# Threshold search of the expert-choice router: counting moved from accumulator outputs on the Vector engine to bf16 matmuls, with a new split of the tokens between Vector and Scalar engines

A Trainium2 kernel in raw Bass, reviewed for correctness before it was run.

## The reference

~~~python
import numpy as np
import jax
import jax.numpy as jnp
def _softmax(x, axis=-1):
    return jax.nn.softmax(x, axis=axis)
def _gelu(x):
    return jax.nn.gelu(x, approximate=True)
def _silu(x):
    return jax.nn.silu(x)
def _sigmoid(x):
    return jax.nn.sigmoid(x)
def _layernorm(x, axis=-1, eps=1e-05):
    m = jnp.mean(x, axis=axis, keepdims=True)
    v = jnp.var(x, axis=axis, keepdims=True)
    return (x - m) / jnp.sqrt(v + eps)
def _scatter_add(tgt, idx, src, axis=0):
    return tgt.at[idx].add(src)
def _segment_sum(src, seg, n):
    return jax.ops.segment_sum(src, seg, n)
kernel_name = 'mk_lm_tower_d2_tok_ids512_r4_522131'
def setup_inputs(seed: int=0):
    np.random.seed(seed)
    _w = jnp.asarray
    def _rec_inputs():
        import jax
        import jax.numpy as jnp
        _rk = jax.random.key(seed)
        x = jax.random.randint(jax.random.fold_in(_rk, 1), (64, 256), 0, 8000, jnp.int32)
        return x
    x = _rec_inputs()
    def _L0_tok_setup():
        import jax, jax.numpy as jnp
        import numpy as np
        VOCAB = 8000
        DIM = 128
        PAD_IDX = 0
        key = jax.random.key(seed)
        k_tok, k_w = jax.random.split(key)
        tensor = jax.random.randint(k_tok, (16, 512), 0, VOCAB, dtype=jnp.int64)
        weight = jax.random.normal(k_w, (VOCAB, DIM), dtype=jnp.float32)
        weight = weight.at[PAD_IDX].set(0.0)
        return {'tensor': tensor, 'weight': weight}
    _L0_tok_all = _L0_tok_setup()
    _L0_tok_in = {k: v for k, v in _L0_tok_all.items() if k in ('weight',)}
    del _L0_tok_all
    def _L0_attn_setup():
        import jax, jax.numpy as jnp
        import numpy as np
        DIM = 128
        HEADS = 8
        def _reference_tuple_inner(x, Wqkv, temperature, Wproj, bproj):
            B, N, C = x.shape
            H = temperature.shape[0]
            D = C // H
            qkv = (x @ Wqkv.T).reshape(B, N, 3, H, D).transpose(2, 0, 3, 1, 4)
            q, k, v = (qkv[0], qkv[1], qkv[2])
            q = jax.nn.relu(q)
            k = jax.nn.relu(k)
            ksum = k.sum(axis=2)
            denom = jnp.clip(jnp.einsum('bhnd,bhd->bhn', q, ksum), 100.0)[..., None]
            attn = jnp.einsum('bhnd,bhne->bhde', k, v) * temperature
            attn1 = jnp.einsum('bhnd,bhde->bhne', q, attn)
            out = attn1 / denom
            y = out.transpose(0, 2, 1, 3).reshape(B, N, C) @ Wproj.T + bproj
            return (y, attn1)
        key = jax.random.key(seed)
        k1, k2, k3, k4 = jax.random.split(key, 4)
        head_dim = DIM // HEADS
        scale = head_dim ** (-0.5)
        x = jax.random.normal(k1, (4, 1024, DIM), dtype=jnp.float32)
        Wqkv = jax.random.normal(k2, (3 * DIM, DIM), dtype=jnp.float32) * DIM ** (-0.5)
        temperature = jnp.ones((HEADS, 1, 1), dtype=jnp.float32) * scale
        Wproj = jax.random.normal(k3, (DIM, DIM), dtype=jnp.float32) * DIM ** (-0.5)
        bproj = jnp.zeros((DIM,), dtype=jnp.float32)
        return {'x': x, 'Wqkv': Wqkv, 'temperature': temperature, 'Wproj': Wproj, 'bproj': bproj}
    _L0_attn_all = _L0_attn_setup()
    _L0_attn_in = {k: v for k, v in _L0_attn_all.items() if k in ('Wqkv', 'temperature', 'Wproj', 'bproj')}
    del _L0_attn_all
    def _L0_ffn_setup():
        import jax, jax.numpy as jnp
        import numpy as np
        NUM_EXPERTS = 32
        GROUP_SIZE = 4
        NUM_GROUPS = NUM_EXPERTS // GROUP_SIZE
        C_CAP = 1.0
        key = jax.random.key(seed)
        ks = jax.random.split(key, 5)
        B, S, H = (16, 512, 128)
        D_FF = int(H * 4 * (2.0 / 3.0))
        x = jax.random.normal(ks[0], (B, S, H), dtype=jnp.float32)
        W_router = jax.random.normal(ks[1], (H, NUM_EXPERTS), dtype=jnp.float32) * (1.0 / np.sqrt(H))
        b_router = jnp.zeros((NUM_EXPERTS,), dtype=jnp.float32)
        W_up = jax.random.normal(ks[2], (NUM_GROUPS, H, D_FF), dtype=jnp.float32) * (1.0 / np.sqrt(H))
        b_up = jnp.zeros((NUM_GROUPS, D_FF), dtype=jnp.float32)
        W_down = jax.random.normal(ks[3], (NUM_EXPERTS, D_FF, H), dtype=jnp.float32) * (1.0 / np.sqrt(D_FF))
        b_down = jnp.zeros((NUM_EXPERTS, H), dtype=jnp.float32)
        return {'x': x, 'W_router': W_router, 'b_router': b_router, 'W_up': W_up, 'b_up': b_up, 'W_down': W_down, 'b_down': b_down}
    _L0_ffn_all = _L0_ffn_setup()
    _L0_ffn_in = {k: v for k, v in _L0_ffn_all.items() if k in ('W_router', 'b_router', 'W_up', 'b_up', 'W_down', 'b_down')}
    del _L0_ffn_all
    def _L1_attn_setup():
        import math
        import jax, jax.numpy as jnp
        import numpy as np
        key = jax.random.key(seed)
        ks = jax.random.split(key, 6)
        b, t, e, h = (4, 256, 128, 8)
        x = jax.random.normal(ks[0], (b, t, e), dtype=jnp.float32)
        s = 0.02
        Wq = jax.random.normal(ks[1], (e, e * h), dtype=jnp.float32) * s
        Wk = jax.random.normal(ks[2], (e, e * h), dtype=jnp.float32) * s
        Wv = jax.random.normal(ks[3], (e, e * h), dtype=jnp.float32) * s
        Wo = jax.random.normal(ks[4], (e * h, e), dtype=jnp.float32) * s
        bo = jnp.zeros((e,), dtype=jnp.float32)
        return {'x': x, 'Wq': Wq, 'Wk': Wk, 'Wv': Wv, 'Wo': Wo, 'bo': bo}
    _L1_attn_all = _L1_attn_setup()
    _L1_attn_in = {k: v for k, v in _L1_attn_all.items() if k in ('Wq', 'Wk', 'Wv', 'Wo', 'bo')}
    del _L1_attn_all
    def _L1_ffn_setup():
        import jax, jax.numpy as jnp
        import numpy as np
        B, S, H, E, K = (8, 1024, 128, 8, 2)
        key = jax.random.key(seed)
        ks = jax.random.split(key, 7)
        s_h = 1.0 / np.sqrt(H)
        s_2h = 1.0 / np.sqrt(2 * H)
        return {'x': jax.random.normal(ks[0], (B, S, H), dtype=jnp.float32), 'gate_w': jax.random.uniform(ks[1], (H, E), minval=-s_h, maxval=s_h, dtype=jnp.float32), 'gate_b': jax.random.uniform(ks[2], (E,), minval=-s_h, maxval=s_h, dtype=jnp.float32), 'w1': jax.random.uniform(ks[3], (E, H, 2 * H), minval=-s_h, maxval=s_h, dtype=jnp.float32), 'b1': jax.random.uniform(ks[4], (E, 2 * H), minval=-s_h, maxval=s_h, dtype=jnp.float32), 'w2': jax.random.uniform(ks[5], (E, 2 * H, H), minval=-s_2h, maxval=s_2h, dtype=jnp.float32), 'b2': jax.random.uniform(ks[6], (E, H), minval=-s_2h, maxval=s_2h, dtype=jnp.float32)}
    _L1_ffn_all = _L1_ffn_setup()
    _L1_ffn_in = {k: v for k, v in _L1_ffn_all.items() if k in ('gate_w', 'gate_b', 'w1', 'b1', 'w2', 'b2')}
    del _L1_ffn_all
    return {'x': x, 'L0_tok_weight': _L0_tok_in['weight'], 'L0_attn_Wqkv': _L0_attn_in['Wqkv'], 'L0_attn_temperature': _L0_attn_in['temperature'], 'L0_attn_Wproj': _L0_attn_in['Wproj'], 'L0_attn_bproj': _L0_attn_in['bproj'], 'L0_ffn_W_router': _L0_ffn_in['W_router'], 'L0_ffn_b_router': _L0_ffn_in['b_router'], 'L0_ffn_W_up': _L0_ffn_in['W_up'], 'L0_ffn_b_up': _L0_ffn_in['b_up'], 'L0_ffn_W_down': _L0_ffn_in['W_down'], 'L0_ffn_b_down': _L0_ffn_in['b_down'], 'L1_attn_Wq': _L1_attn_in['Wq'], 'L1_attn_Wk': _L1_attn_in['Wk'], 'L1_attn_Wv': _L1_attn_in['Wv'], 'L1_attn_Wo': _L1_attn_in['Wo'], 'L1_attn_bo': _L1_attn_in['bo'], 'L1_ffn_gate_w': _L1_ffn_in['gate_w'], 'L1_ffn_gate_b': _L1_ffn_in['gate_b'], 'L1_ffn_w1': _L1_ffn_in['w1'], 'L1_ffn_b1': _L1_ffn_in['b1'], 'L1_ffn_w2': _L1_ffn_in['w2'], 'L1_ffn_b2': _L1_ffn_in['b2']}
def reference(x, L0_tok_weight, L0_attn_Wqkv, L0_attn_temperature, L0_attn_Wproj, L0_attn_bproj, L0_ffn_W_router, L0_ffn_b_router, L0_ffn_W_up, L0_ffn_b_up, L0_ffn_W_down, L0_ffn_b_down, L1_attn_Wq, L1_attn_Wk, L1_attn_Wv, L1_attn_Wo, L1_attn_bo, L1_ffn_gate_w, L1_ffn_gate_b, L1_ffn_w1, L1_ffn_b1, L1_ffn_w2, L1_ffn_b2):
    import jax
    import jax.numpy as jnp
    def _L0_tok_ref(tensor, weight):
        import jax, jax.numpy as jnp
        import numpy as np
        VOCAB = 8000
        DIM = 128
        PAD_IDX = 0
        return jnp.take(weight, tensor, axis=0)
    def _L0_attn_ref(x, Wqkv, temperature, Wproj, bproj):
        import jax, jax.numpy as jnp
        import numpy as np
        DIM = 128
        HEADS = 8
        def _reference_tuple_inner(x, Wqkv, temperature, Wproj, bproj):
            B, N, C = x.shape
            H = temperature.shape[0]
            D = C // H
            qkv = (x @ Wqkv.T).reshape(B, N, 3, H, D).transpose(2, 0, 3, 1, 4)
            q, k, v = (qkv[0], qkv[1], qkv[2])
            q = jax.nn.relu(q)
            k = jax.nn.relu(k)
            ksum = k.sum(axis=2)
            denom = jnp.clip(jnp.einsum('bhnd,bhd->bhn', q, ksum), 100.0)[..., None]
            attn = jnp.einsum('bhnd,bhne->bhde', k, v) * temperature
            attn1 = jnp.einsum('bhnd,bhde->bhne', q, attn)
            out = attn1 / denom
            y = out.transpose(0, 2, 1, 3).reshape(B, N, C) @ Wproj.T + bproj
            return (y, attn1)
        return _reference_tuple_inner(x, Wqkv, temperature, Wproj, bproj)[0]
    def _L0_ffn_ref(x, W_router, b_router, W_up, b_up, W_down, b_down):
        import jax, jax.numpy as jnp
        import numpy as np
        NUM_EXPERTS = 32
        GROUP_SIZE = 4
        NUM_GROUPS = NUM_EXPERTS // GROUP_SIZE
        C_CAP = 1.0
        B, S, H = x.shape
        bs = B * S
        E = NUM_EXPERTS
        k = min(int(bs * C_CAP) // E, bs)
        xf = x.reshape(bs, H)
        h = xf @ W_router + b_router
        Sm = jax.nn.softmax(h, axis=-1)
        G_ek, idx_ek = jax.lax.top_k(Sm.T, k)
        tokens = xf[idx_ek]
        D_FF = W_up.shape[-1]
        tok_g = tokens.reshape(NUM_GROUPS, GROUP_SIZE, k, H)
        up = jnp.einsum('gjkh,ghf->gjkf', tok_g, W_up) + b_up[:, None, None, :]
        act = jax.nn.silu(up).reshape(E, k, D_FF)
        Eout = jnp.einsum('ekf,efh->ekh', act, W_down) + b_down[:, None, :]
        weighted = G_ek[..., None] * Eout
        y = jnp.zeros((bs, H), dtype=x.dtype).at[idx_ek.reshape(-1)].add(weighted.reshape(-1, H))
        return y.reshape(B, S, H)
    def _L1_attn_ref(x, Wq, Wk, Wv, Wo, bo):
        import math
        import jax, jax.numpy as jnp
        import numpy as np
        b, t, e = x.shape
        h = Wq.shape[1] // e
        q = (x @ Wq).reshape(b, t, h, e).transpose(0, 2, 1, 3)
        k = (x @ Wk).reshape(b, t, h, e).transpose(0, 2, 1, 3)
        v = (x @ Wv).reshape(b, t, h, e).transpose(0, 2, 1, 3)
        q = q / math.sqrt(e)
        dot = jnp.einsum('bhqe,bhke->bhqk', q, k)
        causal = jnp.tril(jnp.ones((t, t), dtype=bool))
        dot = jnp.where(causal[None, None], dot, -jnp.inf)
        att = jax.nn.softmax(dot, axis=-1)
        out = jnp.einsum('bhqk,bhke->bhqe', att, v)
        out = out.transpose(0, 2, 1, 3).reshape(b, t, h * e)
        return out @ Wo + bo
    def _L1_ffn_ref(x, gate_w, gate_b, w1, b1, w2, b2):
        import jax, jax.numpy as jnp
        import numpy as np
        B, S, H, E, K = (8, 1024, 128, 8, 2)
        logits = jnp.einsum('bsh,he->bse', x, gate_w) + gate_b
        topk_vals, topk_idx = jax.lax.top_k(logits, K)
        topk_weights = jax.nn.softmax(topk_vals, axis=-1)
        mask = jax.nn.one_hot(topk_idx, E, dtype=topk_weights.dtype)
        weights = jnp.einsum('bske,bsk->bse', mask, topk_weights)
        h = jax.nn.relu(jnp.einsum('bsh,ehf->bsef', x, w1) + b1)
        expert_out = jnp.einsum('bsef,efh->bseh', h, w2) + b2
        return jnp.einsum('bseh,bse->bsh', expert_out, weights)
    h = _L0_tok_ref(x, L0_tok_weight)
    h = h + _L0_attn_ref(_layernorm(h, axis=-1), L0_attn_Wqkv, L0_attn_temperature, L0_attn_Wproj, L0_attn_bproj)
    h = h + _L0_ffn_ref(_layernorm(h, axis=-1), L0_ffn_W_router, L0_ffn_b_router, L0_ffn_W_up, L0_ffn_b_up, L0_ffn_W_down, L0_ffn_b_down)
    h = h + _L1_attn_ref(_layernorm(h, axis=-1), L1_attn_Wq, L1_attn_Wk, L1_attn_Wv, L1_attn_Wo, L1_attn_bo)
    h = h + _L1_ffn_ref(_layernorm(h, axis=-1), L1_ffn_gate_w, L1_ffn_gate_b, L1_ffn_w1, L1_ffn_b1, L1_ffn_w2, L1_ffn_b2)
    return h
_drawn_inputs = setup_inputs
def setup_inputs(seed=0):
    import zlib
    import numpy as np
    out = dict(_drawn_inputs(seed))
    spreads = {'L0_attn_temperature': (0.25, 0.6),
     'L0_attn_bproj': (0.0, 0.1),
     'L0_ffn_b_router': (0.0, 0.364),
     'L0_ffn_b_up': (0.0, 0.416),
     'L0_ffn_b_down': (0.0, 0.311),
     'L1_attn_bo': (0.0, 0.1)}
    factors = {'L1_attn_Wq': 8.0, 'L1_attn_Wk': 8.0, 'L1_ffn_b1': 3.947}
    for name, (base, spread) in spreads.items():
        noise = np.random.default_rng([zlib.crc32(name.encode()), seed]).standard_normal(out[name].shape)
        drawn = base * np.exp(spread * noise) if base else spread * noise
        out[name] = jnp.asarray(drawn.astype(out[name].dtype))
    for name, factor in factors.items():
        out[name] = (out[name] * factor).astype(out[name].dtype)
    return out
~~~

## The kernel before

This version passed the check below.

Parts that the change does not touch are left out, as marked.

~~~python
from contextlib import ExitStack
import concourse.bass as bass
from concourse import mybir
F32 = mybir.dt.float32
F16 = mybir.dt.float16
F32R = mybir.dt.float32r
BF16 = mybir.dt.bfloat16
U32 = mybir.dt.uint32
U16 = mybir.dt.uint16
I32 = mybir.dt.int32
ALU = mybir.AluOpType
ACT = mybir.ActivationFunctionType
AX = mybir.AxisListType
P = 128
C = 128
NTOK = 64 * 256
NT = NTOK // P
TG = 4
NG = NT // TG
EPS = 1e-5
H0, D0 = 8, 16
E0 = 32
CAP = NTOK // E0
FF = 341
FCH = (128, 128, FF - 256)
ROW = C + E0
H1 = 8
E1, F1 = 8, 256
BIG = 1e30
UT = P
PORTS = ((0, 13), (13, 21), (21, 26), (26, 32))
NK = len(PORTS)
XR, WR, YR = 11, 6, 4
REGS = [(g1 - g0) * TG * P + UT for g0, g1 in PORTS]
AREAS = [E1 * (r + UT) for r in REGS]
BASES = [sum(AREAS[:k]) for k in range(NK)]
NUNS = [2 * TG * (g1 - g0) + E1 for g0, g1 in PORTS]
UNIT0 = [sum(NUNS[:k]) for k in range(NK + 1)]
WB = F1 + 2 * C + 2 + C
XW = C + 2
NOWHERE = 1 << 20
def portion(g):
    return [k for k, (g0, g1) in enumerate(PORTS) if g0 <= g < g1][0]
def place_steps():
    steps, at = [], {}
    for k, (g0, g1) in enumerate(PORTS):
        for r in range(NUNS[k] + 2):
            unit = [UNIT0[k] + r - d if 0 <= r - d < NUNS[k] else None for d in range(3)]
            slot = (g1 + 2) * 2 * H1 + r
            if slot < NTOK // (2 * P) * H1:
                at[slot] = len(steps)
            steps.append(unit)
    return steps, at
# ... lines 54 to 63 left out
def lm_tower(nc, x, L0_tok_weight, L0_attn_Wqkv, L0_attn_temperature, L0_attn_Wproj, L0_attn_bproj,
# ... lines 65 to 67 left out
    with ExitStack() as ctx:
        def sb(name, shape, dt=F32):
            return ctx.enter_context(nc.sbuf_tensor(name, shape, dt))
        def sem(name):
            return ctx.enter_context(nc.semaphore(name))
        bank = [ctx.enter_context(nc.psum_tensor(f"bank{n}", [P, 512], F32)) for n in range(8)]
        hbuf = nc.dram_tensor("hbuf", (NTOK, C), F32).ap()
        xrow = nc.dram_tensor("xrow", (NTOK, ROW), F32).ap()
        h3buf = nc.dram_tensor("h3buf", (NTOK, C), F32).ap()
# ... lines 77 to 79 left out
        spread_rows = nc.dram_tensor("spread_rows", (sum(AREAS), XW), F32).ap()
        bundle = nc.dram_tensor("bundle", (E1, P, WB), F32).ap()
        zbuf = nc.dram_tensor("zbuf", (2 * NTOK, C), F32).ap()
# ... lines 83 to 92 left out
        temp = sb("temp", [H0, 1])
        junkf = sb("junkf", [P, CAP], I32)
        slotf = sb("slotf", [P, TG], I32)
        tilef = sb("tilef", [P, 1], I32)
# ... lines 97 to 131 left out
        lg = sb("lg", [P, 2, TG, E0])
        mx = sb("mx", [P, 2, TG])
        sm = sb("sm", [P, 2, TG])
        pg = sb("pg", [P, 2, TG, E0])
        pa = sb("pa", [P, NT, E0])
        kb = sb("kb", [P, NG * P])
        lanes = sb("lanes", [P, P])
        before = sb("before", [P, P])
        slot16 = sb("slot16", [P, CAP], F16)
        slotc = sb("slotc", [P, TG])
        junk = sb("junk", [P, NG * P], BF16)
        half16 = vo_place[:, 0:2].rearrange("p k n -> p (k n)").bitcast(U16)
        thr = sb("thr", [P, 1])
        thrh = sb("thrh", [P, 1])
        thrw = sb("thrw", [P, 2], U32)
        cand = sb("cand", [P, 1])
        keep = sb("keep", [P, 1])
        need = sb("need", [P, 1])
        cnt = sb("cnt", [P, 1])
        cnta = sb("cnta", [P, 1])
        lanesh = mtemp
        candc = sb("candc", [P, 1])
        quota = sb("quota", [P, 1])
        diag = sb("diag", [E0, 2, E0])
        tq = sb("tq", [P, 2, E0])
        pc = sb("pc", [P, E0, P])
        xb = pc[:, 0:4 * TG].rearrange("p (q j) c -> p q j c", q=4)
        sel = sb("sel", [P, 2, P])
        cum = sb("cum", [P, 2, P])
        base = sb("base", [P, 2])
        edge = sb("edge", [P, 2])
        tab = sb("tab", [P, P + 1], F16)
        from0 = sb("from0", [P, CAP], F16)
        oneh = sb("oneh", [P, CAP], F16)
        tbase = sb("tbase", [P, TG])
        cnt4 = sb("cnt4", [P, TG])
        idx = sb("idx", [P, 4, TG], U32)
        xe = sb("xe", [P, 2, TG, ROW])
        xeT = sb("xeT", [P, TG * P])
        wup = sb("wup", [P, 2, FF])
        bup_n = sb("bup_n", [8, FF])
        bupT = sb("bupT", [P, 3, 8])
        bupg = sb("bupg", [P, 3])
# ... lines 175 to 208 left out
        onesb = sb("onesb", [P, P], BF16)
        xr4s = [kb[:, o:o + 8 * XW].rearrange("p (k j c) -> p k j c", k=2, j=TG) for o in (0, 1552)]
        xT4 = kb[:, 1040:1552]
        st4 = sb("st4", [P, TG, 6])
        mv4 = sb("mv4", [P, TG, 2])
# ... lines 214 to 244 left out
        b2s = pcf[:, 3072:4096].rearrange("p (x c) -> p x c", x=E1)
        xu = kb[:, 2592:2592 + XR * XW].rearrange("p (u c) -> p u c", u=XR)
        wu = pa[:].rearrange("p j e -> p (j e)")[:, 0:WR * WB].rearrange("p (u c) -> p u c", u=WR)
        xTu = pcf[:, 0:256].rearrange("p (u t) -> p u t", u=2)
        hTu = pcf[:, 256:768].rearrange("p (u k t) -> p u k t", u=2, k=2)
        yw = pcf[:, 768:1024].rearrange("p (u c) -> p u c", u=2)
        yu = pcf[:, 1024:1536].rearrange("p (u c) -> p u c", u=YR)
        zx = junk[:].bitcast(F32).rearrange("p (q j c) -> p q j c", q=2, j=TG)
        h3x = pcf[:, 2048:3072].rearrange("p (q j c) -> p q j c", q=2, j=TG)
        res = pcf[:, 3072:4096].rearrange("p (q j c) -> p q j c", q=2, j=TG)
        with ExitStack() as early:
            def sbe(name, shape):
                return early.enter_context(nc.sbuf_tensor(name, shape, F32))
# ... lines 258 to 306 left out
        bup_ready = sem("bup_ready")
        cnt_ready = sem("cnt_ready")
        cnt_act_ready = sem("cnt_act_ready")
        cand_ready = sem("cand_ready")
        cnt_mm = sem("cnt_mm")
        find_step = sem("find_step")
        diag_ready = sem("diag_ready")
# ... lines 314 to 358 left out
        NB = NTOK // (2 * P)
        GBANK, VBANK, SBANK, TBANK, OBANK = 0, 2, (3, 4), 5, 1
        S_LAG, N_LAG, T_LAG, O_LAG = 1, 2, 3, 4
# ... lines 362 to 393 left out
        z_in = [sem(f"z_in{p}") for p in range(2)]
        res_step = sem("res_step")
        res_ready = sem("res_ready")
        out_done = [sem(f"out_done{p}") for p in range(2)]
        NU = E0 // 4
        NP = NG // 2
        STEPS, STEP_AT = place_steps()
        INSIDE = len(STEP_AT)
        PER_TABLE = 11
        def upto(c, d):
            return sum(st[d] is not None for st in STEPS[:max(c, 0)])
        def xy_bank(c):
            return bank[6] if c < INSIDE else bank[(6, 1)[(c - INSIDE) % 2]]
        def up_bank(c):
            return bank[7] if c < INSIDE else bank[(7, 5)[(c - INSIDE) % 2]]
        def free_at(c):
            return c if c <= INSIDE else c - 1
        def given(t, q):
            return 16 * len([v for v in range(t) if v % YR == q])
        HALF = NG * P // 2
        HIGH = 14
        COUNTS = HIGH + 1 + 16 + 1
        RESULT_AT = {}
        for k, (g0, g1) in enumerate(PORTS):
            ended = (g1 + 2) * 2 * H1 + NUNS[k] + 2 + 6
            for g in range(g0, g1):
                if ended + 4 * (g - g0) + 3 < NB * H1:
                    RESULT_AT[ended + 4 * (g - g0)] = g
        def rounds(eng, one):
            for w in range(2):
                one(0, w)
            for v in range(1, NP // 2 - 1):
                for w in range(2):
                    one(v, w)
            for w in range(2):
                one(NP // 2 - 1, w)
        def within(i):
            return not isinstance(i, int) or 0 <= i < NP
        block = ctx.enter_context(nc.Block())
        @block.sync
        def _(sp):
            sp.dma_start(idrow[:], x.rearrange("b (t p) -> (b t) p", p=P)).then_inc(w_in, 16)
            sp.dma_start(wqkv_n[:], L0_attn_Wqkv.rearrange("(k p) c -> p k c", p=P)).then_inc(w_in, 16)
# ... lines 437 to 478 left out
            def reload(v, last):
                for q in range(2 if last else 4):
                    e, p = 4 * v + q, q % 2
                    sp.wait_ge(dn_mm, e + 1)
                    load_up(v + q // 2, p)
                    load_down(e + 2, p)
            for v in range(0, NU - 1):
                reload(v, False)
            reload(NU - 1, True)
            def load_h2(n, p):
# ... lines 489 to 563 left out
            store_h(NB - 1)
            late = len(RESULT_AT)
            turn_result(late)
            pad_regions(NK - 1)
# ... lines 568 to 578 left out
        def _(pool):
# ... lines 580 to 589 left out
            pool.affine_select(out=head[:], in_=head[:], compare_op=ALU.is_ge, fill=0.0, base=D0 - 1,
                               pattern=[[-1, P]], channel_multiplier=D0).then_inc(consts, 1)
            pool.memset(lanes[:], 0.0).then_inc(consts2, 1)
            pool.memset(before[:], 1.0).then_inc(consts2, 1)
            pool.memset(ac[:], 1.0).then_inc(consts2, 1)
            pool.iota(junkf[:], pattern=[[1, CAP]], base=0, channel_multiplier=0).then_inc(consts2, 1)
            pool.iota(slotf[:], pattern=[[P, TG]], base=0, channel_multiplier=1).then_inc(consts2, 1)
            pool.iota(tilef[:], pattern=[[0, 1]], base=0, channel_multiplier=P).then_inc(consts2, 1)
# ... lines 598 to 689 left out
            def serve(v, last):
                for q in range(4):
# ... lines 692 to 694 left out
                    if not (first(v) and q == 0):
                        n = 2 * v + (q + 1) // 2 if q % 2 else 2 * v + q // 2
                        pool.wait_ge(added[1 - p], 64 * n)
                    give(e, p, q)
            serve(0, False)
            for v in range(1, NU - 1):
                serve(v, False)
            serve(NU - 1, True)
            for p in range(2):
# ... lines 704 to 724 left out
            def give_unit(t):
                pool.wait_ge(yu_ready, t + 1)
                pool.nop(nofuse=True)
                pool.indirect_dma_start(out=zbuf, out_offset=bass.IndirectOffsetOnAxis(
                    ap=xu[:, t % XR, C + 1:XW].bitcast(U32), axis=0), in_=yu[:, t % YR], in_offset=None,
                    bounds_check=2 * NTOK - 1, oob_is_err=False).then_inc(z_out[t % YR], 16)
            def add_rows(c):
                pool.wait_ge(z_in[c % 2], 32 * (c // 2 + 1))
# ... lines 733 to 766 left out
        def _(act):
# ... lines 768 to 774 left out
            act.activation(mtemp[:], bank[4][:, 0:P], ACT.Copy).then_inc(prep_c, 1)
            def normalise(dst, src, a):
                for j in range(TG):
                    ins = act.activation(dst[:, j, 0:C], src[:, j], ACT.Identity, bias=nm[:, a, j:j + 1], scale=rs[:, a, j:j + 1])
                return ins
            def first_norm(g, w, p):
# ... lines 781 to 793 left out
            def probs_turned(g, p):
                act.wait_ge(pT_mm, g + 1)
                act.activation(kb[:, bass.ds(g * P, P)], bank[4 * p + 3][:, 0:P], ACT.Copy).then_inc(pT_ready, 1)
            def one(v, w):
                i = 2 * v + w
# ... lines 799 to 832 left out
            for p in range(2):
                first_norm(p, 0, p)
            rounds(act, one)
            act.wait_ge(root_ready, NP + 2)
            for p in range(2):
                probs_turned(NG - 4 + p, p)
            for step in (lambda g, p: second_norm(g, p, NP - 1), second_turned, router_exp, probs_turned):
                for p in range(2):
                    step(NG - 2 + p, p)
            for k in range(0, 8, 2):
                act.wait_ge(pcT_mm, k + 1)
                act.activation(pc[:, 4 * k:4 * k + 4], bank[k][:, :].rearrange("p (e t) -> p e t", e=4), ACT.Copy).then_inc(pc_ready, 1)
            act.wait_ge(bup_mm, 1)
            act.activation(bupT[:, 0:2], bank[1][:, 0:16].rearrange("p (k u) -> p k u", k=2), ACT.Copy).then_inc(bup_ready, 1)
            act.activation(bupT[0:FCH[2], 2], bank[1][0:FCH[2], 16:24], ACT.Copy).then_inc(bup_ready, 1)
            words = kb[:].bitcast(U16)
            act.wait_ge(pT_ready, NG)
            act.activation(half16[:, HALF:2 * HALF], words[:, 2 * HALF + 1::2], ACT.Copy).then_inc(cnt_act_ready, 1)
            act.wait_ge(cnt_act_ready, 1)
            for b in range(COUNTS - 1):
                act.wait_ge(cand_ready, b + 1)
                act.activation(junk[:, HALF:2 * HALF], half16[:, HALF:2 * HALF], ACT.Sign, bias=candc[:, 0:1], scale=-1.0,
                               accum_out=cnta[:, 0:1]).then_inc(cnt_act_ready, 1)
                h, part = b // 3, b % 3
                if h < H1 and part == 1:
                    act.wait_ge(wT_mm, h + 1)
                    act.activation(wT[:], bank[2][:, 0:3 * C].rearrange("p (k c) -> p k c", k=3), ACT.Copy).then_inc(wT_ready, 1)
                if 1 <= h <= H1 and part == 0:
                    act.wait_ge(fold_mm, h)
                    act.activation(wqk[:, h - 1], bank[3][:, 0:C], ACT.Copy, scale=float(C) ** -0.5).then_inc(fold_ready, 1)
                    act.activation(wvo[:, h - 1], bank[3][:, C:2 * C], ACT.Copy).then_inc(fold_ready, 1)
                if b == 3 * H1 + 1:
                    act.wait_ge(b1_mm, 1)
                    act.activation(b1T[:].rearrange("p x k -> p k x"), bank[2][:, 0:2 * E1].rearrange("p (k x) -> p k x", k=2), ACT.Copy).then_inc(b1_ready, 1)
            act.wait_ge(bup_ready, 2)
            act.wait_ge(consts2, 10)
            def rows_turned(e):
                act.wait_ge(xeT_mm, e + 1)
                act.activation(xeT[:], bank[0][:, :], ACT.Copy).then_inc(xeT_ready, 1)
            def hidden(v, last):
                if not first(v):
                    act.wait_ge(ac_ready, 12 * v)
                act.activation(bupg[:, 0:2], bupT[:, 0:2, bass.ds(v, 1)].rearrange("p k a -> p (k a)"), ACT.Copy).then_inc(bup_ready, 1)
                act.activation(bupg[0:FCH[2], 2:3], bupT[0:FCH[2], 2, bass.ds(v, 1)], ACT.Copy).then_inc(bup_ready, 1)
                act.wait_ge(bup_ready, 4 + 2 * v)
                for q in range(4):
                    e = 4 * v + q
                    for k in range(3):
                        act.wait_ge(up_mm, 3 * e + k + 1)
                        act.activation(ac[0:FCH[k], k], bank[1 + k][0:FCH[k], :], ACT.Silu, bias=bupg[0:FCH[k], k:k + 1])\
                            .then_inc(ac_ready, 1)
                    if not (last and q == 3):
                        rows_turned(e + 1)
            rows_turned(0)
            hidden(0, False)
            for v in range(1, NU - 1):
                hidden(v, False)
            hidden(NU - 1, True)
            def turned(n, p):
# ... lines 892 to 894 left out
            def exps(u, h):
# ... lines 896 to 898 left out
                s2 = bank[SBANK[h % 2]]
                act.activation(pr[:, h % 4, 0:P], s2[:, 0:P], ACT.Exp, bias=nmax[:, h % 4, 0:1],
                               accum_out=rsum[:, h % 4, 0:1])
                act.activation(pr[:, h % 4, P:3 * P], s2[:, P:3 * P], ACT.Exp, bias=nmax[:, h % 4, 1:2],
                               accum_out=rsum[:, h % 4, 1:2]).then_inc(exp_ready, 1)
            act.wait_ge(fold_ready, 2 * H1)
            act.activation(wqk_part[0][:], wqk[:], ACT.Copy).then_inc(part_ready, 1)
# ... lines 906 to 913 left out
            def unit_step(c):
# ... lines 915 to 918 left out
                if down is not None:
                    if down >= 2:
                        act.wait_ge(yu_ready, down - 1)
                    act.activation(yw[:, down % 2], xy_bank(c)[:, P:2 * P], ACT.Copy, scale=xu[:, down % XR, C:C + 1])\
                        .then_inc(yw_ready, 1)
                if up is not None:
                    act.wait_ge(upu_mm, up + 1)
                    for k in range(2):
                        ins = act.activation(hTu[:, up % 2, k], up_bank(c)[:, k * P:(k + 1) * P], ACT.Relu,
                                             bias=wu[:, up % WR, F1 + 2 * C + k:F1 + 2 * C + k + 1])
                    ins.then_inc(hTu_ready, 1)
            def heads(i, last):
                for p in range(2):
                    n = 2 * i + p
                    for h in range(H1):
# ... lines 934 to 949 left out
                        if (p, h) == (1, 5) and there(i - 1):
                            gaps(i - 1)
            heads(0, False)
            for i in range(1, NB // 2 - 1):
                heads(i, False)
            heads(NB // 2 - 1, True)
            exps(NB * H1 - 1, H1 - 1)
            gates_turned(NG - 1)
            gaps(NG - 1)
            for c in range(INSIDE, len(STEPS)):
                unit_step(c)
        @block.vector
        def _(dve):
# ... lines 963 to 965 left out
            dve.tensor_scalar(headt[:], head[:], temp[:, 0:1], None, ALU.mult).then_inc(prep_c, 1)
            def stats(src, a, steps):
                for j in range(TG):
                    steps.done(dve.bn_stats(st[:, a, j], src[:, j]))
                steps.wait()
                dve.nop(nofuse=True)
# ... lines 972 to 974 left out
            ROOT = 13
            def inv_sqrt(k, steps, v, y, t, h):
# ... lines 977 to 982 left out
                elif k == 2:
                    ins = dve.tensor_scalar(y.bitcast(I32), t.bitcast(I32), -1.0, float(0x5F3759DF), ALU.mult, ALU.add)
                elif k == 3:
                    ins = dve.tensor_scalar(h, h, -0.5, None, ALU.mult)
                elif k % 3 == 1:
                    ins = dve.tensor_tensor(t, y, y, ALU.mult)
                elif k % 3 == 2:
                    ins = dve.tensor_tensor(t, t, h, ALU.mult)
                else:
                    ins = dve.scalar_tensor_tensor(out=y, in0=t, scalar=1.5, in1=y, op0=ALU.add, op1=ALU.mult)
                steps.done(ins)
# ... lines 994 to 1009 left out
            def router_max(g, p, steps):
# ... lines 1011 to 1013 left out
                steps.wait()
                steps.done(dve.tensor_reduce(mx[:, p], lg[:, p], AX.X, ALU.max))
                steps.wait()
                dve.tensor_tensor(lg[:, p], lg[:, p], mx[:, p].unsqueeze(2).to_broadcast([P, TG, E0]), ALU.subtract)\
                    .then_inc(lg_sub, 1)
            def router_probs(g, p, steps):
                dve.wait_ge(lg_exp, g + 1)
                steps.done(dve.tensor_reduce(sm[:, p], lg[:, p], AX.X, ALU.add))
                steps.wait()
                steps.done(dve.reciprocal(sm[:, p], sm[:, p]))
# ... lines 1024 to 1030 left out
            LN_STEPS = 2 * (TG + 1)
            BEFORE = LN_STEPS + ROOT
            ROUND0 = LN_STEPS + ROOT + 4
            ROUND = 2 * LN_STEPS + ROOT + 4 + 8
            def one(v, w):
                i = 2 * v + w
                steps = Steps(dve, dve_step, BEFORE if first(i) else BEFORE + ROUND0 + ROUND * (i - 1))
                base = steps.n
                g0, r0 = 2 * i, 2 * (i - 1)
# ... lines 1040 to 1043 left out
                if more:
                    for p in range(2):
                        first_stats(1 - w, p, 64 * (v + w + 1), steps)
                roots(0 if rear else 2, 4 if more else 2, steps, (2 * i + 2, None if isinstance(i, int) and i < 2 else 2 * i - 2))
                for p in range(2):
                    s4 = bank[4 * p + 1][:, 0:2 * (C + 1)].rearrange("p (b n) -> p b n", b=2)
# ... lines 1050 to 1084 left out
            steps = Steps(dve, dve_step)
            for p in range(2):
                first_stats(0, p, 64, steps)
            roots(2, 4, steps, None)
            assert steps.n == BEFORE
            rounds(dve, one)
            steps = Steps(dve, dve_step, BEFORE + ROUND0 + ROUND * (NP - 1) - LN_STEPS)
            for p in range(2):
                second_stats(NG - 2 + p, p, steps)
            roots(0, 2, steps, (NG, NG - 2))
            for p in range(2):
                router_max(NG - 2 + p, p, steps)
            for p in range(2):
                router_probs(NG - 2 + p, p, steps)
            for k in range(1, 8, 2):
                dve.wait_ge(pcT_mm, k + 1)
                dve.tensor_copy(pc[:, 4 * k:4 * k + 4], bank[k][:, :].rearrange("p (e t) -> p e t", e=4)).then_inc(pc_ready, 1)
            dve.wait_ge(pT_ready, NG)
            words = kb[:].bitcast(U16)
            find = Steps(dve, find_step)
            dve.tensor_scalar(lanesh[:], lanes[:], -0.5, None, ALU.mult)
            find.done(dve.tensor_copy(half16[:, 0:HALF], words[:, 1:2 * HALF:2]))
            find.done(dve.memset(need[:], float(CAP - 2 * HALF)))
            def start(bits):
                dve.memset(candc[:], float(1 << bits - 1) - 0.5).then_inc(cand_ready, 1)
                find.wait()
            def count_of(than, op, src, out):
                dve.tensor_scalar(out, src, than, None, op, ALU.add, accum_out=cnt[:, 0:1]).then_inc(cnt_ready, 1)
            def settle(b, bit):
                dve.wait_ge(cand_ready, b + 1)
                count_of(candc[:, 0:1], ALU.is_ge, half16[:, 0:HALF], junk[:, 0:HALF])
                find.done(dve.tensor_scalar(cand[:], candc[:], -0.5 * bit, None, ALU.add))
                dve.wait_ge(cnt_mm, b + 1)
                find.done(dve.tensor_scalar(keep[:], bank[0][:, 0:1], need[:, 0:1], bit, ALU.is_ge, ALU.mult))
                find.wait()
                if bit > 1.0:
                    dve.tensor_tensor(candc[:], keep[:], cand[:], ALU.add).then_inc(cand_ready, 1)
                else:
                    find.done(dve.tensor_tensor(thr[:], keep[:], cand[:], ALU.add))
                    find.wait()
            start(HIGH)
            for b in range(HIGH):
                settle(b, float(1 << HIGH - 1 - b))
            dve.tensor_scalar(candc[:], thr[:], 0.5, None, ALU.add).then_inc(cand_ready, 1)
            find.done(dve.tensor_copy(thrh[:], thr[:]))
            dve.wait_ge(cand_ready, HIGH + 1)
            count_of(candc[:, 0:1], ALU.is_ge, half16[:, 0:HALF], junk[:, 0:HALF])
            dve.wait_ge(cnt_mm, HIGH + 1)
            find.done(dve.tensor_scalar(need[:], bank[0][:, 0:1], -1.0, float(CAP - 4 * HALF), ALU.mult, ALU.add))
            dve.wait_ge(cnt_act_ready, HIGH + 2)
            find.wait()
            find.done(dve.scalar_tensor_tensor(out=half16, in0=half16, scalar=thrh[:, 0:1], in1=words[:, 0::2],
                                               op0=ALU.is_equal, op1=ALU.mult))
            find.wait()
            start(16)
            for b in range(16):
                settle(HIGH + 1 + b, float(1 << 15 - b))
            find.done(dve.tensor_copy(thrw[:, 0:1], thrh[:]))
            find.done(dve.tensor_copy(thrw[:, 1:2], thr[:]))
            find.wait()
            find.done(dve.tensor_scalar(thrw[:, 0:1], thrw[:, 0:1], 16, None, ALU.logical_shift_left))
            find.wait()
            find.done(dve.tensor_tensor(thrw[:, 0:1], thrw[:, 0:1], thrw[:, 1:2], ALU.bitwise_or))
            find.wait()
            count_of(thrw[:, 0:1].bitcast(F32), ALU.is_gt, kb[:], junk[:])
            dve.wait_ge(cnt_mm, COUNTS)
            find.done(dve.tensor_scalar(quota[:], bank[0][:, 0:1], -1.0, float(CAP), ALU.mult, ALU.add))
            find.wait()
            dve.tensor_scalar(diag[:, 0], ident[0:E0, 0:E0], thrw[0:E0, 0:1].bitcast(F32), None, ALU.mult)
            dve.tensor_scalar(diag[:, 1], ident[0:E0, 0:E0], quota[0:E0, 0:1], None, ALU.mult).then_inc(diag_ready, 1)
            dve.wait_ge(tq_mm, 1)
            dve.tensor_copy(tq[:], bank[1][:, 0:2 * E0].rearrange("p (k e) -> p k e", k=2)).then_inc(tq_ready, 1)
            dve.wait_ge(tq_ready, 1)
            dve.wait_ge(pc_ready, 8)
            dve.wait_ge(consts2, 10)
            def rank(e, n):
                v = pc[:, bass.ds(e, 1)].rearrange("p a t -> p (a t)")
                n.done(dve.tensor_scalar(sel[:, 0], v, tq[:, 0, bass.ds(e, 1)], None, ALU.is_gt))
                n.done(dve.tensor_scalar(sel[:, 1], v, tq[:, 0, bass.ds(e, 1)], None, ALU.is_equal))
                n.wait()
                dve.tensor_tensor_scan(cum[:, 0], ones[:], sel[:, 0], 0.0, ALU.mult, ALU.add)
                dve.tensor_tensor_scan(cum[:, 1], ones[:], sel[:, 1], 0.0, ALU.mult, ALU.add).then_inc(cum_ready, 1)
            def place(e, n):
                dve.wait_ge(base_mm, e + 1)
                n.done(dve.tensor_copy(base[:], bank[7][:, 0:2]))
                n.wait()
                q = tq[:, 1, bass.ds(e, 1)]
                n.done(dve.tensor_scalar(edge[:, 0:1], base[:, 1:2], q, base[:, 0:1], ALU.min, ALU.add))
                n.done(dve.tensor_scalar(sel[:, 1], cum[:, 1], base[:, 1:2], q, ALU.add, ALU.min))
                n.wait()
                n.done(dve.scalar_tensor_tensor(out=tab[:, 0:P], in0=cum[:, 0], scalar=base[:, 0:1], in1=sel[:, 1],
                                                op0=ALU.add, op1=ALU.add))
                n.done(dve.tensor_scalar(from0[:], slot16[:], edge[:, 0:1], None, ALU.is_ge))
                n.wait()
                n.done(dve.tensor_copy(edge[:, 1:2], tab[:, P - 1:P]))
# ... lines 1180 to 1182 left out
            def number(e, q, n, guard):
# ... lines 1184 to 1187 left out
                for c in range(TG):
                    row = bank[5 + c // 2][:, (c % 2) * (P + 1):(c % 2) * (P + 1) + P]
                    ins = dve.tensor_scalar(junk[:, c * P:(c + 1) * P], row, slotc[:, c:c + 1], tbase[:, c:c + 1], ALU.is_le, ALU.add,
                                            accum_out=cnt4[:, c:c + 1])
                    if c == TG - 1:
                        n.done(ins)
# ... lines 1194 to 1207 left out
            PER = 12
# ... lines 1209 to 1216 left out
            def serve(v, last):
                n = Steps(dve, sel_step, pre + 4 * PER * v)
                for q in range(4):
                    e, p = 4 * v + q, q % 2
                    if not (last and q >= 2):
                        number(e + 2, (q + 2) % 4, n, None if first(v) and q < 2 else 64 * (2 * v + q // 2))
                    else:
                        dve.wait_ge(added[p], 64 * (2 * v + q // 2))
                    if not (last and q >= 1):
# ... lines 1226 to 1230 left out
                return n.n
            assert serve(0, False) == 4 * PER
            for v in range(1, NU - 1):
                serve(v, False)
            serve(NU - 1, True)
            PREP = 2 + 1 + 13
# ... lines 1237 to 1258 left out
            def maxima(u, h):
                dve.wait_ge(s_mm, u + 1)
                s2 = bank[SBANK[h % 2]]
                dve.tensor_reduce(nmax[:, h % 4, 0:1], s2[:, 0:P], AX.X, ALU.max, negate=True)
                dve.tensor_reduce(nmax[:, h % 4, 1:2], s2[:, P:3 * P], AX.X, ALU.max, negate=True).then_inc(max_ready, 1)
            def inverses(u, h):
                dve.wait_ge(exp_ready, u + 1)
# ... lines 1266 to 1380 left out
            TABLE_PARTS = 7
# ... lines 1382 to 1468 left out
            GATE_SLOTS = {(0, 4): gate_stats, (0, 7): gate_norm, (1, 4): gate_top,
                          (1, 5): gate_mask, (1, 6): gate_weights}
            slots(0, False)
            slots(1, False)
            for i in range(2, NB // 2 - 1):
                slots(i, False)
            slots(NB // 2 - 1, True)
            U = NB * H1
# ... lines 1477 to 1498 left out
            def results(c):
# ... lines 1500 to 1505 left out
                dve.tensor_tensor(res[:, p], res[:, p], h3x[:, p], ALU.add).then_inc(res_ready, 1)
            late = len(RESULT_AT)
            for c in range(INSIDE, len(STEPS)):
                unit_out(c)
                for r in range(3):
# ... lines 1511 to 1515 left out
        def _(pe):
# ... lines 1517 to 1597 left out
                    ins.then_inc(y_mm, 1)
            rounds(pe, one)
            for p in range(2):
                turn_probs(NG - 4 + p, p)
            for step in (second_turn, logits, turn_probs):
                for p in range(2):
                    step(NG - 2 + p, p)
            pe.wait_ge(pa_ready, NG)
            pe.wait_ge(pT_ready, NG)
            for k in range(8):
                for j in range(4):
                    ins = pe.transpose(bank[k][:, j * P:(j + 1) * P], pa[:, :, 4 * k + j], ident[:])
                ins.then_inc(pcT_mm, 1)
            pe.wait_ge(w_c, 16 * 9)
            pe.wait_ge(pc_ready, 8)
            for k in range(3):
                ins = pe.transpose(bank[1][0:FCH[k], 8 * k:8 * k + 8], bup_n[:, k * P:k * P + FCH[k]], ident[0:8, 0:8])
            ins.then_inc(bup_mm, 1)
            pe.wait_ge(bup_ready, 2)
            pe.wait_ge(lanes_s, 4)
            def count(b):
                pe.wait_ge(cnt_ready, b + 1)
                if b == COUNTS - 1:
                    pe.matmul(bank[0][:, 0:1], lanes[:], cnt[:, 0:1], start=True, stop=True).then_inc(cnt_mm, 1)
                else:
                    pe.matmul(bank[0][:, 0:1], lanes[:], cnt[:, 0:1], start=True, stop=False)
                    pe.wait_ge(cnt_act_ready, b + 2)
                    pe.matmul(bank[0][:, 0:1], lanesh[:], cnta[:, 0:1], start=False, stop=True).then_inc(cnt_mm, 1)
            pe.wait_ge(w_c, 16 * 9)
            for b in range(COUNTS):
                count(b)
                h, part = b // 3, b % 3
                if h < H1 and part == 0:
                    if h > 0:
                        pe.wait_ge(wT_ready, h)
                    for k, w in enumerate((wqn, wkn, wvn)):
                        ins = pe.transpose(bank[2][:, k * C:(k + 1) * C], w[:, h * C:(h + 1) * C], ident[:])
                    ins.then_inc(wT_mm, 1)
                if h < H1 and part == 2:
                    pe.wait_ge(wT_ready, h + 1)
                    if h > 0:
                        pe.wait_ge(fold_ready, 2 * h)
                    pe.matmul(bank[3][:, 0:C], wT[:, 0], wT[:, 1], start=True, stop=True)
                    pe.matmul(bank[3][:, C:2 * C], wT[:, 2], won[:, h], start=True, stop=True).then_inc(fold_mm, 1)
                if b == 3 * H1:
                    pe.wait_ge(wT_ready, H1)
                    for k in range(2):
                        ins = pe.transpose(bank[2][:, k * E1:(k + 1) * E1], b1n[:, k * P:(k + 1) * P], ident[0:E1, 0:E1])
                    ins.then_inc(b1_mm, 1)
# ... lines 1647 to 1670 left out
            def serve(v, last):
                for q in range(4):
# ... lines 1673 to 1693 left out
                    ins.then_inc(dn_mm, 1)
            serve(0, False)
            for v in range(1, NU - 1):
                serve(v, False)
            serve(NU - 1, True)
            pe.wait_ge(fold_ready, 2 * H1)
# ... lines 1700 to 1702 left out
            PARTS = ((1, 0), (0, 1), (0, 0))
# ... lines 1704 to 1710 left out
            def scores(u, h, p, n):
# ... lines 1712 to 1714 left out
                if not isinstance(u, int) or u >= 2:
                    pe.wait_ge(exp_ready, u - 1)
                pe.matmul(s2[:, 0:P], g[:, 0:P], xT3[:, p, 0:P], start=True, stop=False)
                pe.matmul(s2[:, 0:P], identb[:], causal[:], start=False, stop=True)
                pe.matmul(s2[:, 2 * P:3 * P], identb[:], causal[:], start=True, stop=False, skip_group_check=True)
                pe.matmul(s2[:, P:3 * P], g[:, P:2 * P], xT3[:, p], start=False, stop=True, skip_group_check=True)\
                    .then_inc(s_mm, 1)
            def turns(u, h):
# ... lines 1723 to 1728 left out
            def sums(u, h, p, n):
# ... lines 1730 to 1735 left out
                v0, v1 = (vo[:, p, j, h * C:(h + 1) * C] for j in range(2))
                pe.matmul(o[:, 0:P], prT[:, h % 2, 0:P], v0, start=(h == 0), stop=False, skip_group_check=True)
                pe.matmul(o[:, P:2 * P], prT[:, h % 2, P:2 * P], v0, start=False, stop=False, skip_group_check=True)
                pe.matmul(o[:, P:2 * P], prT[:, h % 2, 2 * P:3 * P], v1, start=False, stop=(h == H1 - 1),
                          skip_group_check=True).then_inc(head_mm, 1)
            def unit_step(c):
                x, up, down = STEPS[c]
# ... lines 1743 to 1763 left out
            def slots(i, last):
                for p in range(2):
                    n = 2 * i + p
                    for h in range(H1):
# ... lines 1768 to 1776 left out
                        if h % 2 == 0:
# ... lines 1778 to 1781 left out
                            for k in range(2):
                                for m, (a, b) in enumerate(PARTS):
                                    ins = pe.matmul(bank[GBANK][:, k * 2 * P:(k + 1) * 2 * P], wqk_part[a][:, h + k], x_part[b][:, p],
                                                    start=(m == 0), stop=(m == 2))
# ... lines 1786 to 1834 left out
            U = NB * H1
# ... lines 1836 to 1852 left out
_INS = ['x', 'L0_tok_weight', 'L0_attn_Wqkv', 'L0_attn_temperature', 'L0_attn_Wproj', 'L0_attn_bproj',
# ... lines 1854 to 1856 left out
def kernel(**inputs):
# ... lines 1858 to 1863 left out
    for name in _INS:
        a = _np.ascontiguousarray(inputs[name])
        arrays[f"in_{name}_dram"] = a
        args.append(nc.dram_tensor(f"in_{name}_dram", a.shape, _mybir.dt.from_np(a.dtype), kind="ExternalInput").ap())
    args.append(nc.dram_tensor("out_0_dram", (64, 256, C), F32, kind="ExternalOutput").ap())
# ... lines 1869 to 1872 left out
~~~

## The change

The change speeds up the 32 counting rounds of the bitwise threshold search. The Vector engine now only compares and writes 0/1 marks to `junk` in pieces, without an accumulator output. The tensor engine sums those marks through `lanes16` into `bank[0][:, 0:P]` piece by piece while later pieces are still being compared, and one `tensor_reduce` finishes the count. Because comparing is now cheaper on the Vector engine, it takes 3328 of the 4096 columns and the Scalar engine keeps 768 for its Sign count.

~~~diff
--- before.py
+++ after.py
@@ -149,8 +149,9 @@
         need = sb("need", [P, 1])
         cnt = sb("cnt", [P, 1])
         cnta = sb("cnta", [P, 1])
         lanesh = mtemp
+        lanes16 = sb("lanes16", [P, P], BF16)
         candc = sb("candc", [P, 1])
         quota = sb("quota", [P, 1])
         diag = sb("diag", [E0, 2, E0])
         tq = sb("tq", [P, 2, E0])
@@ -411,8 +412,12 @@
         def given(t, q):
             return 16 * len([v for v in range(t) if v % YR == q])
         HALF = NG * P // 2
         HIGH = 14
+        ATOK = 768
+        DTOK = NG * P - ATOK
+        PIECES = ((0, 1408), (1408, 2816), (2816, DTOK))
+        LAST_PIECES = tuple((k * 1024, (k + 1) * 1024) for k in range(4))
         COUNTS = HIGH + 1 + 16 + 1
         RESULT_AT = {}
         for k, (g0, g1) in enumerate(PORTS):
             ended = (g1 + 2) * 2 * H1 + NUNS[k] + 2 + 6
@@ -850,9 +855,9 @@
             act.activation(half16[:, HALF:2 * HALF], words[:, 2 * HALF + 1::2], ACT.Copy).then_inc(cnt_act_ready, 1)
             act.wait_ge(cnt_act_ready, 1)
             for b in range(COUNTS - 1):
                 act.wait_ge(cand_ready, b + 1)
-                act.activation(junk[:, HALF:2 * HALF], half16[:, HALF:2 * HALF], ACT.Sign, bias=candc[:, 0:1], scale=-1.0,
+                act.activation(junk[:, DTOK:], half16[:, DTOK:], ACT.Sign, bias=candc[:, 0:1], scale=-1.0,
                                accum_out=cnta[:, 0:1]).then_inc(cnt_act_ready, 1)
                 h, part = b // 3, b % 3
                 if h < H1 and part == 1:
                     act.wait_ge(wT_mm, h + 1)
@@ -1102,21 +1107,27 @@
             dve.wait_ge(pT_ready, NG)
             words = kb[:].bitcast(U16)
             find = Steps(dve, find_step)
             dve.tensor_scalar(lanesh[:], lanes[:], -0.5, None, ALU.mult)
+            dve.tensor_copy(lanes16[:], lanes[:])
             find.done(dve.tensor_copy(half16[:, 0:HALF], words[:, 1:2 * HALF:2]))
-            find.done(dve.memset(need[:], float(CAP - 2 * HALF)))
+            find.done(dve.memset(need[:], float(CAP - 2 * ATOK)))
             def start(bits):
                 dve.memset(candc[:], float(1 << bits - 1) - 0.5).then_inc(cand_ready, 1)
                 find.wait()
-            def count_of(than, op, src, out):
-                dve.tensor_scalar(out, src, than, None, op, ALU.add, accum_out=cnt[:, 0:1]).then_inc(cnt_ready, 1)
+            def compare(than, op, src, pieces):
+                for a, b in pieces:
+                    dve.tensor_scalar(junk[:, a:b], src[:, a:b], than, None, op).then_inc(cnt_ready, 1)
+            def add_up(b):
+                dve.wait_ge(cnt_mm, b + 1)
+                find.done(dve.tensor_reduce(cnt[:], bank[0][:, 0:P], AX.X, ALU.add))
+                find.wait()
             def settle(b, bit):
                 dve.wait_ge(cand_ready, b + 1)
-                count_of(candc[:, 0:1], ALU.is_ge, half16[:, 0:HALF], junk[:, 0:HALF])
+                compare(candc[:, 0:1], ALU.is_ge, half16, PIECES)
                 find.done(dve.tensor_scalar(cand[:], candc[:], -0.5 * bit, None, ALU.add))
-                dve.wait_ge(cnt_mm, b + 1)
-                find.done(dve.tensor_scalar(keep[:], bank[0][:, 0:1], need[:, 0:1], bit, ALU.is_ge, ALU.mult))
+                add_up(b)
+                find.done(dve.tensor_scalar(keep[:], cnt[:], need[:, 0:1], bit, ALU.is_ge, ALU.mult))
                 find.wait()
                 if bit > 1.0:
                     dve.tensor_tensor(candc[:], keep[:], cand[:], ALU.add).then_inc(cand_ready, 1)
                 else:
@@ -1127,11 +1138,11 @@
                 settle(b, float(1 << HIGH - 1 - b))
             dve.tensor_scalar(candc[:], thr[:], 0.5, None, ALU.add).then_inc(cand_ready, 1)
             find.done(dve.tensor_copy(thrh[:], thr[:]))
             dve.wait_ge(cand_ready, HIGH + 1)
-            count_of(candc[:, 0:1], ALU.is_ge, half16[:, 0:HALF], junk[:, 0:HALF])
-            dve.wait_ge(cnt_mm, HIGH + 1)
-            find.done(dve.tensor_scalar(need[:], bank[0][:, 0:1], -1.0, float(CAP - 4 * HALF), ALU.mult, ALU.add))
+            compare(candc[:, 0:1], ALU.is_ge, half16, PIECES)
+            add_up(HIGH)
+            find.done(dve.tensor_scalar(need[:], cnt[:], -1.0, float(CAP - 4 * ATOK), ALU.mult, ALU.add))
             dve.wait_ge(cnt_act_ready, HIGH + 2)
             find.wait()
             find.done(dve.scalar_tensor_tensor(out=half16, in0=half16, scalar=thrh[:, 0:1], in1=words[:, 0::2],
                                                op0=ALU.is_equal, op1=ALU.mult))
@@ -1145,11 +1156,12 @@
             find.done(dve.tensor_scalar(thrw[:, 0:1], thrw[:, 0:1], 16, None, ALU.logical_shift_left))
             find.wait()
             find.done(dve.tensor_tensor(thrw[:, 0:1], thrw[:, 0:1], thrw[:, 1:2], ALU.bitwise_or))
             find.wait()
-            count_of(thrw[:, 0:1].bitcast(F32), ALU.is_gt, kb[:], junk[:])
-            dve.wait_ge(cnt_mm, COUNTS)
-            find.done(dve.tensor_scalar(quota[:], bank[0][:, 0:1], -1.0, float(CAP), ALU.mult, ALU.add))
+            dve.wait_ge(cnt_act_ready, COUNTS)
+            compare(thrw[:, 0:1].bitcast(F32), ALU.is_gt, kb, LAST_PIECES)
+            add_up(COUNTS - 1)
+            find.done(dve.tensor_scalar(quota[:], cnt[:], -1.0, float(CAP), ALU.mult, ALU.add))
             find.wait()
             dve.tensor_scalar(diag[:, 0], ident[0:E0, 0:E0], thrw[0:E0, 0:1].bitcast(F32), None, ALU.mult)
             dve.tensor_scalar(diag[:, 1], ident[0:E0, 0:E0], quota[0:E0, 0:1], None, ALU.mult).then_inc(diag_ready, 1)
             dve.wait_ge(tq_mm, 1)
@@ -1615,15 +1627,18 @@
             ins.then_inc(bup_mm, 1)
             pe.wait_ge(bup_ready, 2)
             pe.wait_ge(lanes_s, 4)
             def count(b):
-                pe.wait_ge(cnt_ready, b + 1)
-                if b == COUNTS - 1:
-                    pe.matmul(bank[0][:, 0:1], lanes[:], cnt[:, 0:1], start=True, stop=True).then_inc(cnt_mm, 1)
-                else:
-                    pe.matmul(bank[0][:, 0:1], lanes[:], cnt[:, 0:1], start=True, stop=False)
-                    pe.wait_ge(cnt_act_ready, b + 2)
-                    pe.matmul(bank[0][:, 0:1], lanesh[:], cnta[:, 0:1], start=False, stop=True).then_inc(cnt_mm, 1)
+                pieces = LAST_PIECES if b == COUNTS - 1 else PIECES
+                for k, (c0, c1) in enumerate(pieces):
+                    if k == len(pieces) - 1 and b < COUNTS - 1:
+                        pe.wait_ge(cnt_act_ready, b + 2)
+                        pe.matmul(bank[0][:, 0:1], lanesh[:], cnta[:, 0:1], start=False, stop=False, skip_group_check=True)
+                    pe.wait_ge(cnt_ready, len(PIECES) * b + k + 1)
+                    for c in range(c0, c1, P):
+                        ins = pe.matmul(bank[0][:, 0:P], lanes16[:], junk[:, c:c + P], start=(c == 0), stop=(c + P == pieces[-1][1]),
+                                        skip_group_check=True)
+                ins.then_inc(cnt_mm, 1)
             pe.wait_ge(w_c, 16 * 9)
             for b in range(COUNTS):
                 count(b)
                 h, part = b // 3, b % 3
~~~

## The check

The check is the build for the chip, then a run in the instruction-level simulator with its race detector on. The run must end, and the outputs must be finite and agree with the reference within bounds. The ways it can end:

A. it passes
B. a data race: two accesses to the same memory (SBUF, PSUM or DRAM) that nothing orders, a PSUM bank conflict among them
C. a semaphore race: a wait that different increments can meet, or an increment or clear that is not ordered with a wait and can change what the wait sees
D. deadlock or hang: instructions wait on each other for ever, whether the build finds the cycle, the simulator stops, or the run times out
E. NaN or inf turns up in an output or on the way
F. wrong values: finite, but they differ from the reference by more than the check allows
G. a read of memory that was never written or still holds another tile's data, or an access out of bounds
H. the build refuses the kernel: no space, an operand or instruction that the hardware rules do not allow, or a check of the builder such as low-precision accumulation
I. the chip stops the program with an error

## The review, before the run

**`half16`: writers against the new readers.** Two engines fill it. DVE writes columns 0..2047 (`half16[:, 0:HALF]`), and ACT writes 2048..4095 (`act.activation(half16[:, HALF:2 * HALF], words[:, 2 * HALF + 1::2], ACT.Copy).then_inc(cnt_act_ready, 1)`). The change leaves these fills alone but moves the reading split to `DTOK` = 4096 − 768 = 3328.

DVE therefore now reads 0..3327 in `compare(candc[:, 0:1], ALU.is_ge, half16, PIECES)`. Piece 1 is 1408..2816 and piece 2 is 2816..3328. Columns 2048..3327 are ACT's product. Before the change, DVE's counting rounds on `half16` read only its own half.

What orders ACT's copy before the first comparison? DVE's waits ahead of it, after its last `pc` copy, are:
- `pT_ready` ≥ NG, which comes before ACT's copy.
- `find_step`, which is DVE's own semaphore.
- `cand_ready` ≥ 1, which is raised by DVE's own memset in `start`.

None carries ACT's copy. `act.wait_ge(cnt_act_ready, 1)` protects ACT only. DVE's first `cnt_act_ready` wait is `HIGH + 2`, after the first phase.

From `settle(1)` on, the order does exist. `add_up(0)` waits for `cnt_mm` ≥ 1, and PE issued that last matmul after `cnt_act_ready` ≥ 2. In `settle(0)`, pieces 1 and 2 come before that wait.

The two engines are also close in time. ACT must first wait for `bup_mm` and do two `bupT` copies before its 2048-element copy. DVE starts its own copy straight after its last `pc` copy. This is the place that deserves the least trust. One wait on `cnt_act_ready` ≥ 1 ahead of the search would close it.

**`junk`.** DVE writes 0..3327 and ACT writes 3328..4095, which are disjoint. DVE rewrites its part only after `add_up` has waited for the round's last matmul. The last round writes all 4096 columns after `dve.wait_ge(cnt_act_ready, COUNTS)`. ACT raises 1 + 31 = 32 = COUNTS. Safe.

**`cnt_ready`.** It gets three increments per round for rounds 0..30, then four. PE waits for 3b + k + 1, up to 93 + 4 = 97, and DVE raises 97. Safe.

**`bank[0]`.** The `c == 0` matmul starts columns 0..127. All others, and the `lanesh` matmul into column 0, accumulate on columns already written. DVE reads after `cnt_mm`, and `find.wait()` follows the reduce. PE's next start waits for a later comparison. No collision. `stop` falls on 3328 or 4096, both multiples of 128.

**`cnta`, `candc`.** ACT's next round needs the next `cand_ready`, which comes after `cnt_mm`. Safe.

**`half16` rewrite.** The masked write waits for `cnt_act_ready` ≥ 16, when ACT's round 14 has finished reading. Safe.

**`lanes16`.** It is written by DVE ahead of every comparison, and PE reads it after `cnt_ready` ≥ 1. This is the same pattern as `lanesh`. Safe.

**Numerics.** Marks 0/1 are exact in bf16 and sums are fp32. ACT's 768 columns on four lanes give `above = 2*768 − 0.5*sum`, so `need = CAP − 2 * ATOK`, then `CAP − 4 * ATOK` in the second phase. Both are right.

**Build.** The operands pair bf16 with bf16 and fp32 with fp32. No accumulation is written to bf16. `lanes16` costs 256 bytes per partition; the whole SBUF sum is not visible, which leaves a small risk.

If the race went unreported, a stale first count could choose a wrong top bit and give wrong values. An order-based detector reports the access pair first.

A 6%, B 85%, C 1%, D 1%, E 1%, F 2%, G 2%, H 2%, I 0%

Forecast: B

## The result

The version failed with a data race.

~~~text
RaceCondition: Single-core race (core 0)
READ(vo_place) without proper synchronization with prior op WRITE(vo_place) which is Activation instruction #588, but this READ is only synchronized with Activation instructions through #581.
Prior Instruction I-15766 : ACT Activation wait:S[pT_ready]>=32 out=[dt.uint16@vo_place_set+2048:[[8192, 128], [1, 2048]]] in=[dt.uint16@kb_set+4097:[[8192, 128], [2, 2048]], 0, 1, 0] func=ActivationFunctionType.Copy  update:S[cnt_act_ready]++1
Current Instruction I-23899 : DVE TensorScalarPtr out=[dt.bfloat16@junk_set+1408:[[4096, 128], [1, 1408]]] in=[dt.uint16@vo_place_set+1408:[[8192, 128], [1, 1408]], dt.float32@candc_set:[[1, 128], [1, 1]]] op0=AluOpType.is_ge reverse0=False op1=AluOpType.bypass reverse1=False apply_transpose=False is_tensor_scalar_addr=False is_scalar_tensor_tensor=False is_tensor_tensor_scan=False negate_second_output=False  update:S[cnt_ready]++1
~~~

## The repair

A later version passed the same check. Against the failing version:

~~~diff
--- before.py
+++ after.py
@@ -1127,18 +1127,19 @@
                 find.done(dve.tensor_scalar(cand[:], candc[:], -0.5 * bit, None, ALU.add))
                 add_up(b)
                 find.done(dve.tensor_scalar(keep[:], cnt[:], need[:, 0:1], bit, ALU.is_ge, ALU.mult))
                 find.wait()
                 if bit > 1.0:
                     dve.tensor_tensor(candc[:], keep[:], cand[:], ALU.add).then_inc(cand_ready, 1)
                 else:
                     find.done(dve.tensor_tensor(thr[:], keep[:], cand[:], ALU.add))
                     find.wait()
+            dve.wait_ge(cnt_act_ready, 1)
             start(HIGH)
             for b in range(HIGH):
                 settle(b, float(1 << HIGH - 1 - b))
             dve.tensor_scalar(candc[:], thr[:], 0.5, None, ALU.add).then_inc(cand_ready, 1)
             find.done(dve.tensor_copy(thrh[:], thr[:]))
             dve.wait_ge(cand_ready, HIGH + 1)
             compare(candc[:, 0:1], ALU.is_ge, half16, PIECES)
             add_up(HIGH)
             find.done(dve.tensor_scalar(need[:], cnt[:], -1.0, float(CAP - 4 * ATOK), ALU.mult, ALU.add))
~~~

## Why

**The fault.** The change moves the reading split of `half16` from column 2048 to `DTOK` = 4096 − 768 = 3328, but leaves the filling split where it was. DVE still fills columns 0..2047 with `half16[:, 0:HALF]`. ACT still fills 2048..4095 with `act.activation(half16[:, HALF:2 * HALF], words[:, 2 * HALF + 1::2], ACT.Copy).then_inc(cnt_act_ready, 1)`. From now on DVE compares columns 0..3327, so 2048..3327 is data made by another engine.

Before the change, each engine's first search rounds read only what it had filled itself. `act.wait_ge(cnt_act_ready, 1)` orders ACT behind its own copy, and that was enough. DVE had no such wait ahead of its first rounds and needed none there.

**The message.** `half16` is a view of `vo_place`. The write starts at `vo_place_set+2048` and covers 2048 elements, which is ACT's copy. The read starts at `vo_place_set+1408` and covers 1408 elements, columns 1408..2815, which is the second entry of `PIECES`. The overlap is 2048..2815. The first entry, 0..1407, touches only DVE's own columns, so the second is the first that can be caught.

The message names no round, but the code leaves only `settle(0)`:

- On the way there, after its last `pc` copy, DVE waits on `pT_ready`, on its own `find_step`, and on `cand_ready`, which its own memset in `start` raises. None of these comes after ACT's copy.
- From `settle(1)` on, `add_up(0)` has waited for `cnt_mm` ≥ 1. PE raises that only after `pe.wait_ge(cnt_act_ready, b + 2)`, so the copy is covered.

The instruction numbers fit. Between the last `probs_turned` and the copy, ACT issues four `pc` copies and two `bupT` copies, so the copy is the seventh activation after the last `probs_turned`. The message says DVE is synchronised through #581 and the write is #588, seven later. That makes #581 the activation behind `dve.wait_ge(pT_ready, NG)`, assuming the numbers count activations with their waits folded in. The printed write does carry its wait on `pT_ready`.

**The repair.** It is one line, `dve.wait_ge(cnt_act_ready, 1)` ahead of `start(HIGH)`. ACT's first increment of `cnt_act_ready` is the copy itself. The second comes from round 0's Sign, which waits for `cand_ready` ≥ 1, and DVE raises that only after the new wait. The value 1 can therefore mean nothing but the finished copy.

This is a true edge from producer to consumer, so it cures the fault and does not merely quiet the detector. It also closes no cycle. ACT's copy stands behind `bup_mm`, which needs all eight `pc_ready`, and DVE's four `pc` copies come earlier in its program than the new wait.

The repair diff holds no other line, and that version passed. The matmul counting, the `cnt_ready` counts, the bank use and the `need` arithmetic therefore passed unchanged.

**Not settled.** The run stopped at the race, so it does not show whether DVE would in fact have read old contents, nor how large the error would have been.

## On a chip

Yes, it can do harm: the architecture page of the Trainium skill says the engines run their own instruction streams and meet only at semaphores, and the code has no semaphore between ACT's copy and DVE's first comparison. If DVE came first, round 0 would count old contents of `vo_place`, which can choose a wrong top bit of the threshold and so the wrong tokens. Whether the timing on a chip lets DVE come first is not shown.

## The review in hindsight

The review was right. The deciding step was to ask, column by column, who fills `half16` once the reading split had moved to 3328, and then to list the waits DVE passes between its last `pc` copy and its first comparison. It found that `pT_ready`, `find_step` and `cand_ready` carry nothing of ACT's copy and that `act.wait_ge(cnt_act_ready, 1)` guards ACT alone.

It also saw that `add_up(0)` supplies the order from `settle(1)` on, which confines the race to the first round, and that pieces 1 and 2 are the exposed ones. The tool caught piece 1. The wait it proposed, `cnt_act_ready` ≥ 1 ahead of the search, is the line of the repair.

The places it closed as safe (`junk`, `cnt_ready`, `bank[0]`, `lanes16`, the constants with `ATOK`) stayed as they were in the version that passed.

## What to carry to other kernels

When work is split again between two engines, look for every place where the old split is written, the code that fills the buffer as well as the code that reads it. Where the two splits now differ, an engine reads what another one made, and a wait that was enough for private halves may no longer cover it. Check the first trip on its own: a loop's later trips may be ordered by its own feedback semaphore, which says nothing about the trip before that semaphore's first wait.
